# A change to a kernel

A Trainium2 kernel in raw Bass. Each change is traced through the code before it is run; then its result is given, and at the end why.

## The inputs

From the reference program:

~~~python
kernel_name = 'mk_gnn_resnorm_d2_gnn_r8_e57a64'
~~~

The reference program's inputs, by name, type and shape:

~~~text
x: float32 [12500, 64]
src: int32 [400000]
dst: int32 [400000]
L0_gnn_W1: float32 [128, 64]
L0_gnn_b1: float32 [64]
L0_gnn_W2: float32 [64, 64]
L0_gnn_b2: float32 [64]
L1_gnn_W: float32 [64, 256]
L1_gnn_att_src: float32 [1, 4, 64]
L1_gnn_att_dst: float32 [1, 4, 64]
L1_gnn_bias: float32 [64]
~~~

## The kernel

This version passes the check below. Parts that the changes do not touch are left out, as marked.

~~~python
import concourse.bass as bass
from concourse import mybir
from contextlib import ExitStack
N, E, D, H = 12500, 400000, 64, 4
P = 128
NB = -(-N // P)
LAST = N - (NB - 1) * P
TG = 8
GE = TG * P
GS = 8
TS = TG * GS
NT = E // P
NG = -(-E // GE)
NS = -(-NG // GS)
G = NS * GS
T = G * TG
EP = T * P
XW = D + 1 + H
UW = H * (D + 1)
YW = UW + H + 1
BIG = 2.0 ** 100
STEPS = G + NB - 1
PAST = GS + 3
BF = 3 * D
PADNODE = 1000000
NC = -(-NT // P)
RL = NT - (NC - 1) * P
NU = -(-NC // 4)
NCH = 7
BC = NB // NCH
LN_OPS = 7
EPS = 1e-5
def build(nc, x, src, dst, W1, b1, W2, b2, W, att_src, att_dst, bias, out, q_dram, x_dram, srcT_dram,
          dstT_dram, dst_dram):
    f32, i32, bf16 = mybir.dt.float32, mybir.dt.int32, mybir.dt.bfloat16
    ALU, ACT, AX = mybir.AluOpType, mybir.ActivationFunctionType, mybir.AxisListType
    ds = bass.ds
    ctx = ExitStack()
    with ctx:
        def sb(name, shape, dt=f32):
            return ctx.enter_context(nc.sbuf_tensor(name, shape, dt))
        def sem(name):
            return ctx.enter_context(nc.semaphore(name))
# ... lines 44 to 46 left out
        S = sb("S", [P, 4 * TG, P], bf16)
        ST = sb("ST", [P, TG, P], bf16)
        Y = sb("Y", [P, TG, YW])
# ... lines 50 to 56 left out
        edgeM = sb("edgeM", [P, 2 * TS, H])
# ... lines 58 to 60 left out
        identb = sb("identb", [P, P], bf16)
        iotaf = rowX[:, 0:P]
        iota = sb("iota", [P, P], bf16)
        blk = sb("blk", [P, NB])
        Bt = sb("Bt", [1, GS + G + 1], i32)
        rel = sb("rel", [P, TG], bf16)
        adst = sb("adst", [P, NB, H])
        adp = sb("adp", [P, NB, 3, H], bf16)
        Mx = sb("Mx", [P, NB, H])
        adx = sb("adx", [P, TG, H])
        zz = sb("zz", [P, 2, TG, H])
        lz = sb("lz", [P, 2, TG, H])
        dw = sb("dw", [P, TG, H])
        wb = sb("wb", [P, TG, H])
        nz = sb("nz", [P, 3, H])
        mnew = sb("mnew", [P, H])
        warm = sb("warm", [P, 2])
        dd = sb("dd", [P, 2, H])
        ee = sb("ee", [P, 2, H])
        Tm = sb("Tm", [P, H, D + 1])
# ... lines 81 to 99 left out
        pu = ctx.enter_context(nc.psum_tensor("pu", [P, 2 * 512], f32))
        ps = [ctx.enter_context(nc.psum_tensor(f"ps{i}", [P, 512], f32)) for i in range(6)]
# ... lines 102 to 104 left out
        acc = state[:, :].rearrange("p (b h d) -> p b h d", h=H, d=D + 1)
        g0 = big[:, 0:TS * BF].bitcast(bf16).rearrange("p (t k d) -> p t k d", k=3, d=D)
        g0r = big[:, 0:TS * BF].bitcast(bf16).rearrange("p (t d) -> p t d", d=BF)
        g1 = big[:, 0:2 * TS * XW].rearrange("p (t d) -> p t d", d=XW)
# ... lines 109 to 111 left out
        az2 = Yf[:, 2 * TG * D:3 * TG * D]
        h2 = Yf[:, 3 * TG * D:4 * TG * D]
        h2p = rowX[:, 0:3 * TG * D // 2].bitcast(bf16).rearrange("p (k c) -> p k c", k=3)
        h1T = rowA[:, 0:4 * P].rearrange("p (t e) -> p t e", e=P)
        Sf = S[:, 2 * TG:4 * TG, :].rearrange("p t n -> p (t n)").bitcast(f32).rearrange("p (t n) -> p t n", n=P)
# ... lines 117 to 123 left out
        s = {n: sem("s_" + n) for n in names}
        idx_in = [sem("idx_in0"), sem("idx_in1")]
        dst_in = [sem("dst_in0"), sem("dst_in1")]
        gath = [[sem(f"gath{l}{p}") for p in range(2)] for l in range(2)]
        row_in = sem("row_in")
        free_d = sem("free_d")
        gdone = sem("gdone")
        LAGS = [{"rel": 0, "S": 0, "stp0": 0, "stp1": 0, "sts0": 0, "sts1": 0, "z0": 0, "z1": 0, "az0": 0,
                 "az1": 0, "h0": 1, "h1": 1, "htp0": 1, "htp1": 1, "hts0": 1, "hts1": 1, "z2": 1, "az2": 1,
                 "h2": 2, "hi": 2, "rest": 2, "mid": 2, "lo": 2, "U": 3, "acc": 4},
                {"rel": 0, "S": 0, "stp0": 0, "stp1": 0, "sts0": 0, "sts1": 0, "ad": 1, "adx": 1, "zz": 1,
                 "lz": 1, "dw": 1, "w": 1, "sf0": 1, "sf1": 2, "y0": 2, "y1": 2, "U0": 2, "U1": 2, "nz": 3,
                 "nl": 3, "np": 3, "mnew": 3, "dd": 3, "e": 3, "mb": 3, "tm": 3, "old": 3, "acc": 3}]
        L = [{n: sem(f"l{l}_{n}") for n in LAGS[l]} for l in range(2)]
        class Turn:
            def __init__(self, eng, l, sn, r=0, b=0, tail=-1):
                self.eng, self.l, self.sn, self.r, self.b, self.tail = eng, l, sn, r, b, tail
                self.values = {}
            def has(self, lag):
                return lag > self.tail
            def after(self, stage, back):
                if back not in self.values:
                    value = self.sn + (PAST + 1 - back)
                    self.values[back] = value if isinstance(value, int) else self.eng.snap(value)
                self.eng.wait_ge(L[self.l][stage], self.values[back])
        class Past:
            def __init__(self, eng, name, n, top):
                self.eng, self.top = eng, top
                self.regs = [eng.alloc_register(f"{name}{j}") for j in range(n)]
                for x in self.regs:
                    eng.reg_mov(x, 0)
            def back(self, n):
                return self.eng.snap(self.regs[n - 1], min_val=0, max_val=self.top)
            def push(self, value):
                for a, b in zip(self.regs[::-1], self.regs[-2::-1]):
                    self.eng.reg_mov(a, b)
                self.eng.reg_mov(self.regs[0], value)
        def tails(eng, l, turn):
            for k in range(4 if l == 0 else 3):
                turn(Turn(eng, l, STEPS + k, tail=k))
        def prime(eng, l, names):
            for n in names.split():
                eng.sem_inc(L[l][n], PAST - LAGS[l][n])
        spl = sem("split")
        clean = sem("clean")
        dvs = sem("sg_chain")
        sgp, sgv = sem("sg_pe"), sem("sg_dve")
        lnv = sem("ln_dve")
# ... lines 172 to 179 left out
        def supers(eng, body):
            with eng.Fori(0, NS // 2) as q:
                body(q * 2, q, 0)
                body(q * 2 + 1, q, 1)
            if NS % 2:
                body(NS - 1, NS // 2, 0)
        def apart(eng):
            eng.sem_inc(idle, 1)
        def steps(eng, l, i, first, turn):
            apart(eng)
            with eng.Fori(0, GS) as r:
                g = i * GS + r
                b0 = eng.snap(first, min_val=0, max_val=NB - 1)
                b1 = eng.value_load(Bt[0:1, ds(g + (GS + 1), 1)], min_val=0, max_val=NB - 1)
                with eng.Fori(b0, b1 + 1) as b:
                    turn(Turn(eng, l, eng.snap(g + b), r, b))
                eng.reg_mov(first, b1)
        def first_block(eng, name):
            first = eng.alloc_register(name)
            eng.reg_mov(first, eng.value_load(Bt[0:1, GS:GS + 1], min_val=0, max_val=NB - 1))
            return first
        @block.sync
        def _(sp):
# ... lines 203 to 233 left out
            for l in range(2):
                def chunk(i, q, half):
                    sp.wait_ge(gdone, i + (l * NS + 1))
                    sp.dma_start(idx[:, half, :], srcT_dram[:, ds(i * TS, TS)]).then_inc(idx_in[half], 16)
                    sp.wait_ge(free_d, i + (l * NS + 1))
                    sp.dma_start(dstc[:, half, :], dstT_dram[:, ds(i * TS, TS)]).then_inc(dst_in[half], 16)
                    if l:
                        sp.wait_ge(sgv, i * 4 + 1)
                        for h in range(H):
                            sp.dma_start(rowD[h * GS:(h + 1) * GS, :],
                                         dst_dram[ds(i * (GS * GE), GS * GE)].rearrange("(g e) -> g e", g=GS)
                                         ).then_inc(row_in, 16)
# ... lines 246 to 248 left out
                if l == 0:
                    sp.wait_ge(tab1["v"], 2 * (NB // 2) + 1)
                    sp.dma_start(x_dram.rearrange("(b p) d -> p b d", p=P), x1).then_inc(x_out, 16)
            sp.wait_ge(L[1]["acc"], STEPS + PAST)
            for h in range(H):
                sp.dma_start(wf[(h % 2) * D:(h % 2 + 1) * D, h // 2, :], W[:, h * D:(h + 1) * D]
# ... lines 255 to 262 left out
        def _(pool):
            nc.gpsimd.iota(iotaf[:, :], [[1, P]], base=0, channel_multiplier=0,
                           allow_small_or_imprecise_dtypes=True).then_inc(s["cst"], 1)
            nc.gpsimd.iota(blk[:, :], [[P, NB]], base=0, channel_multiplier=0,
                           allow_small_or_imprecise_dtypes=True).then_inc(s["cst"], 1)
            nc.gpsimd.memset(ident[:, :], 0.0).then_inc(s["idn"], 1)
            pool.wait_ge(s["idn"], 1)
            nc.gpsimd.affine_select(out=ident[:, :], in_=ident[:, :], compare_op=ALU.not_equal, fill=1.0,
                                    base=0, pattern=[[-1, P]], channel_multiplier=1).then_inc(s["idn"], 1)
            for l in range(2):
# ... lines 273 to 278 left out
                def gathers(i, q, half):
                    n = q + 1 + (0 if l == 0 else (NS - NS // 2 if half == 0 else NS // 2))
                    pool.wait_ge(idx_in[half], n * 16)
                    gone = pool.value_load(Bt[0:1, ds(i * GS, 1)], min_val=0, max_val=NB - 1)
                    pool.wait_ge(L[l]["y1" if l else "z1"], i * GS + gone + (PAST - GS))
                    apart(pool)
                    for t in range(TS):
                        o = (g1 if l else g0r)[:, half * TS + t, :]
                        nc.gpsimd.indirect_dma_start(
                            o, None, x_dram if l else q_dram,
                            bass.IndirectOffsetOnAxis(ap=idx[:, half, t:t + 1], axis=0)
                        ).then_inc(gath[l][half], 16)
                supers(pool, gathers)
        @block.vector
        def _(dve):
            v = nc.vector
            count = [0]
            def link(ins):
                count[0] += 1
                ins.then_inc(vch, 1)
                dve.wait_ge(vch, count[0])
# ... lines 300 to 333 left out
            link(v.tensor_copy(b2p[:, 1, :], b2r[:, 1, :]))
            v.tensor_tensor(b2p[:, 2, :], b2r[:, 1, :], b2p[:, 1, :], ALU.subtract).then_inc(s["b2"], 1)
            dve.wait_ge(s["cst"], 2)
            dve.wait_ge(s["idn"], 2)
            link(v.tensor_copy(iota[:, :], iotaf[:, :]))
            v.tensor_copy(identb[:, :], ident[:, :]).then_inc(s["idb"], 1)
            with dve.Fori(0, NB // 2) as k:
                dve.wait_ge(tab0["m"], k + 1)
# ... lines 342 to 344 left out
                def part(n):
                    return pq[:, ds(k * 2, 2), n, :]
                def split(n, ins):
                    ins.then_inc(spl, 1)
                    dve.wait_ge(spl, k * 3 + n)
                split(1, v.tensor_copy(part(0), pv))
                split(2, v.tensor_tensor(res, pv, part(0), ALU.subtract))
                split(3, v.tensor_copy(part(1), res))
                v.tensor_tensor(part(2), res, part(1), ALU.subtract).then_inc(tab0["v"], 1)
            def hv(ap, h):
                return ap[:, h * 4:(h + 1) * 4, :]
            def onehot(k, half, buf):
                k.after("S", 1)
                v.tensor_scalar(rel[:, :], dstc[:, half, ds(k.r * TG, TG)], blk[:, ds(k.b, 1)], None,
                                ALU.subtract).then_inc(L[k.l]["rel"], 1)
                k.after("rel", 0)
                v.tensor_tensor(S[:, ds(buf, TG), :], iota[:, :].unsqueeze(1).to_broadcast([P, TG, P]),
                                rel[:, :].unsqueeze(2).to_broadcast([P, TG, P]),
                                ALU.is_equal).then_inc(L[k.l]["S"], 1)
            blocks = Past(dve, "block", 4, NB - 1)
            def turn0(half):
                m = L[0]
                def turn(k):
                    if k.has(4):
                        b = blocks.back(4 - max(k.tail, 0))
                        k.after("U", 4)
                        k.after("acc", 5)
                        v.tensor_tensor(x0[:, ds(b, 1), :], x0[:, ds(b, 1), :],
                                        ps[6][:, 0:D].unsqueeze(1), ALU.add).then_inc(m["acc"], 1)
                    if k.has(0):
                        onehot(k, half, (k.sn % 4) * TG)
                    if k.has(2):
                        k.after("az2", 2)
                        if k.tail >= 0:
                            k.after("lo", 3)
                        v.tensor_tensor(h2, ps[7][:, :], az2, ALU.max).then_inc(m["h2"], 1)
                    if k.has(1):
                        for h in range(2):
                            k.after(f"az{h}", 1)
                            v.tensor_tensor(hv(h1, h), ps[4 + h][:, 0:256].rearrange("p (t d) -> p t d", d=D),
                                            hv(az1, h), ALU.max).then_inc(m[f"h{h}"], 1)
                    if k.has(2):
                        k.after("hi", 2)
                        v.tensor_tensor(h2, h2, h2p[:, 0, :], ALU.subtract).then_inc(m["rest"], 1)
                        k.after("mid", 2)
                        v.tensor_tensor(h2p[:, 2, :], h2, h2p[:, 1, :], ALU.subtract).then_inc(m["lo"], 1)
                    if k.has(0):
                        blocks.push(k.b)
                return turn
            first0 = first_block(dve, "first0")
            def steps0(i, q, half):
                dve.wait_ge(dst_in[half], (q + 1) * 16)
                steps(dve, 0, i, first0, turn0(half))
                dve.sem_inc(free_d, 1)
            prime(dve, 0, "rel S h0 h1 h2 rest lo acc")
            dve.sem_inc(free_d, 2)
            for n in (2, 3, 4, 5, 6, 7):
# ... lines 402 to 407 left out
            tails(dve, 0, turn0(0))
            dve.wait_ge(L[0]["acc"], STEPS + PAST)
            link(v.memset(x1[:, :, D:D + 1], 1.0))
            def norm(first, y, o):
                base = first
                with dve.Fori(0, NCH) as c:
# ... lines 414 to 417 left out
                    def lk(ins):
                        k[0] += 1
                        ins.then_inc(lnv, 1)
                        dve.wait_ge(lnv, c * LN_OPS + (base * NCH * LN_OPS + k[0]))
# ... lines 422 to 425 left out
                    lk(v.tensor_reduce(vv, ln_t, AX.X, ALU.add))
                    v.tensor_scalar(vv, vv, 1.0 / D, EPS, ALU.mult, ALU.add).then_inc(lna, 1)
                    dve.wait_ge(lna, c * 2 + (base * 2 * NCH + 2))
                    apart(dve)
# ... lines 430 to 432 left out
            with dve.Fori(0, NB // 2) as k:
# ... lines 434 to 436 left out
                pv = ps[5][:, 0:4 * H].rearrange("p (b c) -> p b c", b=2)
                v.tensor_copy(x1[:, ds(k * 2, 2), D + 1:XW], pv[:, :, 0:H]).then_inc(tab1["v"], 1)
                v.tensor_copy(adst[:, ds(k * 2, 2), :], pv[:, :, H:2 * H]).then_inc(tab1["v"], 1)
            dve.wait_ge(tab1["v"], 2 * (NB // 2) + 1)
            link(v.tensor_copy(adp[:, :, 0, :], adst[:, :, :]))
            link(v.tensor_tensor(Mx[:, :, :], adst[:, :, :], adp[:, :, 0, :], ALU.subtract))
            link(v.tensor_copy(adp[:, :, 1, :], Mx[:, :, :]))
            link(v.tensor_tensor(adp[:, :, 2, :], Mx[:, :, :], adp[:, :, 1, :], ALU.subtract))
            link(v.tensor_tensor(Mx[:, :, :], x1[:, :, D + 1:XW], adst[:, :, :], ALU.add))
            link(v.scalar_tensor_tensor(Mx[:, :, :], Mx[:, :, :], 0.2, Mx[:, :, :], ALU.mult, ALU.max))
            for h in range(H):
                link(v.tensor_copy(acc[:, :, h, :], x1[:, :, 0:D + 1]))
            link(v.memset(S[:, :, :], 0.0))
            link(v.memset(rowR[:, 0:1], -BIG))
            link(v.memset(rowR[:, GE:GE + 1], -BIG))
            link(v.memset(ps[2][:, :], 0.0))
            link(v.memset(ps[6][:, :], 0.0))
            link(v.memset(ps[7][:, :], 0.0))
            link(v.memset(Y[:, :, :], 0.0))
            link(v.memset(mnew[:, :], 0.0))
            link(v.memset(warm[:, :], 0.0))
            link(v.memset(wb[:, :, :], 0.0))
            prime(dve, 1, "rel S adx zz lz dw y0 y1 nz nl np mnew dd old acc")
            dve.sem_inc(clean, 1)
            def maxima(i, q, half):
                def lk(n, ins):
                    ins.then_inc(dvs, 1)
                    dve.wait_ge(dvs, i * 8 + n)
                dve.wait_ge(row_in, i * (16 * H) + 16 * H)
                lk(1, v.tensor_tensor(rowR[:, 1:GE], rowD[:, 1:GE], rowD[:, 0:GE - 1], ALU.not_equal))
                lk(2, v.tensor_scalar(rowR[:, 1:GE], rowR[:, 1:GE], -BIG, None, ALU.mult))
                dve.wait_ge(gath[1][half], q * (16 * TS) + 16 * TS)
                dve.sem_inc(gdone, 1)
                gt = g1[:, half * TS:(half + 1) * TS, D + 1:XW].rearrange("p (g j) h -> p j h g", j=TG)
                for h in range(H):
                    a = v.tensor_copy(edgeA[:, :, h * GS:(h + 1) * GS], gt[:, :, h, :])
                a.then_inc(sgv, 1)
                dve.wait_ge(sgp, i * 2 + 1)
                for h in range(2):
                    lk(3 + h, v.tensor_tensor_scan(rowF[:, h * 512:h * 512 + 512],
                                                   rowR[:, h * 512:h * 512 + 512], ps[3 + h][0:32, :],
                                                   -BIG if h == 0 else rowF[:, 511:512], ALU.add, ALU.max))
                rowM = rowD[:, :].bitcast(f32)
                v.tensor_tensor_scan(rowM[:, ::-1], rowR[:, 1:GE + 1][:, ::-1], rowF[:, ::-1],
                                     -BIG, ALU.add, ALU.max).then_inc(sgv, 1)
                dve.wait_ge(sgv, i * 4 + 3)
                v.tensor_scalar(rowF[0:GS, :], rowR[0:GS, 1:GE + 1], -1.0, None, ALU.is_lt).then_inc(sgv, 1)
                dve.wait_ge(sgp, i * 2 + 2)
                own = ds(half * TS, TS)
                pm = ps[5][:, 0:TG * 32].rearrange("p (j h g) -> p j h g", j=TG, h=H)
                for h in range(H):
                    a = v.tensor_copy(edgeM[:, own, h].rearrange("p (g j) -> p j g", j=TG), pm[:, :, h, :])
                lk(5, a)
                fl = ps[5][:, 256:256 + TG * GS].rearrange("p (j g) -> p j g", j=TG)
                lk(6, v.tensor_copy(edgeE[:, own, H].rearrange("p (g j) -> p j g", j=TG), fl))
                lk(7, v.tensor_tensor(edgeE[:, own, 0:H], edgeM[:, own, :],
                                      edgeE[:, own, H:H + 1].to_broadcast([P, TS, H]), ALU.mult))
                lk(8, v.tensor_scalar(edgeE[:, own, H].rearrange("p (g j) -> p j g", j=TG), fl, BIG, None,
                                      ALU.mult))
                dve.sem_inc(sgv, 1)
            tiles = Past(dve, "tile", 2, 2 * TS - TG)
            blocks1 = Past(dve, "blk", 3, NB - 1)
            def weigh(k, h, at):
                k.after(f"U{h}", 3)
                rows = slice(h * 4, h * 4 + 4)
                v.tensor_tensor(Y[:, rows, 0:UW].rearrange("p t (h d) -> p t h d", h=H),
                                g1[:, ds(at + h * 4, 4), 0:D + 1].unsqueeze(2).to_broadcast([P, 4, H, D + 1]),
                                wb[:, rows, :].unsqueeze(3).to_broadcast([P, 4, H, D + 1]),
                                ALU.mult).then_inc(L[1][f"y{h}"], 1)
            def turn1(half):
                m = L[1]
                def turn(k):
                    t = max(k.tail, 0)
                    if k.has(2):
                        at = tiles.back(2 - t)
                        k.after("w", 2)
                        weigh(k, 0, at)
                    if k.has(0):
                        k.after("sf1", 2)
                        onehot(k, half, (k.sn % 2) * TG)
                    if k.has(3):
                        b = blocks1.back(3 - t)
                        mb = Mx[:, ds(b, 1), :]
                        bank = ((k.sn + 1) % 2) * 512 + UW
                        k.after("U1", 3)
                        k.after("mb", 4)
                        v.tensor_tensor(nz[:, 0:1, :], pu[:, ds(bank, H)].unsqueeze(1), adst[:, ds(b, 1), :],
                                        ALU.add).then_inc(m["nz"], 1)
                        k.after("nz", 3)
                        v.scalar_tensor_tensor(nz[:, 1, :], nz[:, 0, :], 0.2, nz[:, 0, :], ALU.mult, ALU.max
                                               ).then_inc(m["nl"], 1)
                        k.after("nl", 3)
                        v.scalar_tensor_tensor(nz[:, 2, :], pu[:, ds(bank + H, 1)].to_broadcast([P, H]), -BIG,
                                               nz[:, 1, :], ALU.add, ALU.add).then_inc(m["np"], 1)
                        k.after("np", 3)
                        v.tensor_tensor(mnew[:, :].unsqueeze(1), nz[:, 2:3, :], mb, ALU.max
                                        ).then_inc(m["mnew"], 1)
                        k.after("mnew", 3)
                        v.tensor_tensor(dd[:, 0:1, :], mb, mnew[:, :].unsqueeze(1), ALU.subtract)
                        v.tensor_tensor(dd[:, 1, :], nz[:, 2, :], mnew[:, :], ALU.subtract).then_inc(m["dd"], 1)
                    if k.has(2):
                        weigh(k, 1, at)
                    if k.has(3):
                        ab = acc[:, ds(b, 1), :, :].rearrange("p b h d -> p (b h) d")
                        k.after("e", 3)
                        v.tensor_tensor(ab, ab, ee[:, 0, :].unsqueeze(2).to_broadcast([P, H, D + 1]), ALU.mult
                                        ).then_inc(m["old"], 1)
                        k.after("old", 3)
                        k.after("tm", 3)
                        v.tensor_tensor(ab, ab, Tm[:, :, :], ALU.add).then_inc(m["acc"], 1)
                    if k.has(1):
                        at = tiles.back(1)
                        k.after("ad", 1)
                        v.tensor_reduce(adx[:, :, :],
                                        ps[2][:, 0:TG * 3 * H].rearrange("p (t k h) -> p t h k", k=3, h=H),
                                        AX.X, ALU.add).then_inc(m["adx"], 1)
                        k.after("adx", 1)
                        v.tensor_tensor(zz[:, 0], g1[:, ds(at, TG), D + 1:XW], adx[:, :, :], ALU.add)
                        v.tensor_tensor(zz[:, 1], edgeM[:, ds(at, TG), :], adx[:, :, :], ALU.add
                                        ).then_inc(m["zz"], 1)
                        zf = zz[:, :, :, :].rearrange("p a t h -> p (a t h)")
                        k.after("zz", 1)
                        v.scalar_tensor_tensor(lz[:, :, :, :].rearrange("p a t h -> p (a t h)"), zf, 0.2, zf,
                                               ALU.mult, ALU.max).then_inc(m["lz"], 1)
                        k.after("lz", 1)
                        v.tensor_tensor(dw[:, :, :], lz[:, 0], lz[:, 1], ALU.subtract).then_inc(m["dw"], 1)
                    if k.has(0):
                        tiles.push(k.r * TG + half * TS)
                        blocks1.push(k.b)
                return turn
            first1 = first_block(dve, "first1")
            def steps1(i, q, half):
                maxima(i, q, half)
                dve.wait_ge(dst_in[half], (q + 1 + (NS - NS // 2 if half == 0 else NS // 2)) * 16)
                steps(dve, 1, i, first1, turn1(half))
                dve.sem_inc(free_d, 1)
            supers(dve, steps1)
            tails(dve, 1, turn1(0))
            dve.wait_ge(L[1]["acc"], STEPS + PAST)
            link(v.tensor_scalar(Mx[:, :, :], acc[:, :, :, D], 1e-16, None, ALU.add))
            link(v.reciprocal(Mx[:, :, :], Mx[:, :, :]))
            link(v.tensor_scalar(Mx[:, :, :], Mx[:, :, :], 1.0 / H, None, ALU.mult))
            link(v.memset(ones[:, :], 1.0))
            o2 = Y[:, 0:2, 0:H * D].rearrange("p t (h d) -> p t h d", h=H)
            with dve.Fori(0, NB // 2) as k:
# ... lines 582 to 588 left out
                v.tensor_tensor(x1[:, ds(k * 2, 2), 0:D], x1[:, ds(k * 2, 2), 0:D],
                                ps[6][:, 0:2 * D].rearrange("p (b d) -> p b d", b=2), ALU.add).then_inc(fin["v"], 1)
            dve.wait_ge(fin["v"], NB // 2 + 1)
            norm(1, lambda c: x1[:, ds(c * BC, BC), 0:D], lambda c: x1[:, ds(c * BC, BC), 0:D])
        @block.tensor
        def _(pe):
# ... lines 595 to 608 left out
            with pe.Fori(0, NB // 2) as k:
                pe.wait_ge(tab0["st"], k + 1)
                for j in range(2):
                    last = t_.transpose(ps[4][0:D + 1, j * P:j * P + P], st2[:, j, :], ident[:, :])
                last.then_inc(tab0["tp"], 1)
                pe.wait_ge(tab0["tc"], k + 1)
                pe.wait_ge(tab0["v"], k + 1)
                for j in range(2):
                    last = t_.matmul(ps[5][:, j * 2 * D:(j + 1) * 2 * D], stT[:, j, :], w1[:, :],
                                     start=True, stop=True)
                last.then_inc(tab0["m"], 1)
            pe.wait_ge(s["bt"], 2)
            def transposes(k, buf):
                k.after("S", 0)
                for h in range(2):
                    k.after(f"sts{h}", 1)
                    o = ps[h][:, 0:2 * P].bitcast(bf16)
                    for t in range(4):
                        last = t_.transpose(o[:, t * P:t * P + P], S[:, ds(buf + (h * 4 + t), 1), :]
                                            .rearrange("p a n -> p (a n)"), identb[:, :])
                    last.then_inc(L[k.l][f"stp{h}"], 1)
            def turn0(half):
                m = L[0]
                def turn(k):
                    if k.has(0):
                        transposes(k, (k.sn % 4) * TG)
                    if k.has(3):
                        buf = ((k.sn + 1) % 4) * TG
                        k.after("lo", 3)
                        k.after("acc", 4)
                        for t in range(TG):
                            for j in range(3):
                                last = t_.matmul(ps[6][:, 0:D],
                                                 S[:, ds(buf + t, 1), :].rearrange("p a n -> p (a n)"),
                                                 h2p[:, j, t * D:t * D + D], start=(t + j == 0),
                                                 stop=(t == TG - 1 and j == 2))
                        last.then_inc(m["U"], 1)
                    if k.has(1):
                        for h in range(2):
                            k.after(f"h{h}", 1)
                            k.after(f"hts{h}", 2)
                            for j in range(2):
                                last = t_.transpose(ps[2 + h][:, j * P:j * P + P],
                                                    h1[:, h * 4 + 2 * j:h * 4 + 2 * j + 2, :]
                                                    .rearrange("p t d -> p (t d)"), ident[:, :])
                            last.then_inc(m[f"htp{h}"], 1)
                    if k.has(0):
                        for h in range(2):
                            k.after(f"sts{h}", 0)
                            for j in range(3):
                                t_.matmul(ps[4 + h][:, 0:256], identb[:, :],
                                          g0[:, ds(k.r * TG + (half * TS + 4 * h), 4), j, :], start=(j == 0),
                                          stop=False, skip_group_check=True)
                            for t in range(4):
                                for j in range(3):
                                    last = t_.matmul(ps[4 + h][:, t * D:t * D + D], ST[:, h * 4 + t, :],
                                                     pq[:, ds(k.b, 1), j, 0:D], start=False,
                                                     stop=(t == 3 and j == 2), skip_group_check=True)
                            last.then_inc(m[f"z{h}"], 1)
                    if k.has(1):
                        k.after("h2", 2)
                        t_.matmul(ps[7][:, :], onesb[:, :], b2q[:, :], start=True, stop=False,
                                  skip_group_check=True)
                        for j in range(4):
                            if j % 2 == 0:
                                k.after(f"hts{j // 2}", 1)
                            last = t_.matmul(ps[7][:, j * P:j * P + P], h1T[:, j, :], w2d[:, :], start=False,
                                             stop=(j == 3), skip_group_check=True)
                        last.then_inc(m["z2"], 1)
                return turn
            first0 = first_block(pe, "pe_first0")
            def steps0(i, q, half):
                pe.wait_ge(gath[0][half], q * (16 * TS) + 16 * TS)
                pe.sem_inc(gdone, 1)
                steps(pe, 0, i, first0, turn0(half))
# ... lines 684 to 701 left out
            def turns(i):
                pe.wait_ge(sgv, i * 4 + 2)
                apart(pe)
                for j in range(TG):
                    last = t_.transpose(ps[3 + j // 4][0:32, (j % 4) * P:(j % 4) * P + P], edgeA[:, j, :], ident[:, :])
                last.then_inc(sgp, 1)
                rowM = rowD[:, :].bitcast(f32)
                pe.wait_ge(sgv, i * 4 + 4)
                apart(pe)
                for j in range(TG):
                    t_.transpose(ps[5][:, j * 32:j * 32 + 32], rowM[:, j * P:(j + 1) * P], ident[0:32, 0:32])
                for j in range(TG):
                    last = t_.transpose(ps[5][:, 256 + j * GS:256 + j * GS + GS],
                                        rowF[0:GS, j * P:(j + 1) * P], ident[0:GS, 0:GS])
                last.then_inc(sgp, 1)
            def sums(k, h):
                k.after(f"sf{h}", 2)
                k.after(f"y{h}", 2)
                for t in range(h * 4, h * 4 + 4):
                    last = t_.matmul(pu[:, ds((k.sn % 2) * 512, YW)], Sf[:, t, :], Y[:, t, :], start=(t == 0),
                                     stop=(t == 7))
                last.then_inc(L[1][f"U{h}"], 1)
            def turn(k):
                if k.has(1):
                    k.after("adx", 2)
                    for h in range(2):
                        k.after(f"sts{h}", 1)
                        for t in range(h * 4, h * 4 + 4):
                            last = t_.matmul(ps[2][:, t * 3 * H:(t + 1) * 3 * H], ST[:, t, :],
                                             adp[:, ds(pe_blocks.back(1), 1), :, :]
                                             .rearrange("p b k h -> p (b k h)"), start=True, stop=True)
                    last.then_inc(L[1]["ad"], 1)
                if k.has(2):
                    k.after("acc", 4)
                    sums(k, 0)
                if k.has(0):
                    transposes(k, (k.sn % 2) * TG)
                if k.has(2):
                    sums(k, 1)
                if k.has(0):
                    pe_blocks.push(k.b)
            pe_blocks = Past(pe, "pe_block", 1, NB - 1)
            first1 = first_block(pe, "pe_first1")
            def steps1(i, q, half):
                turns(i)
                steps(pe, 1, i, first1, turn)
            prime(pe, 1, "stp0 stp1 ad U0 U1")
            pe.wait_ge(clean, 2)
            supers(pe, steps1)
            tails(pe, 1, turn)
            pe.wait_ge(s["wf"], 16 * (H + 1))
            with pe.Fori(0, NB // 2) as k:
                pe.wait_ge(fin["st"], k + 1)
                for j in range(2):
                    for u in range(2):
                        last = t_.transpose(ps[4][:, (j * 2 + u) * P:(j * 2 + u + 1) * P],
                                            Y[:, j, u * P:u * P + P], ident[:, :])
                last.then_inc(fin["tp"], 1)
# ... lines 760 to 768 left out
        def _(act):
# ... lines 770 to 781 left out
            for k, table in enumerate((srcT, dstT)):
                for q in range(NU):
                    act.wait_ge(s["rt"], k * NU + q + 1)
                    n = min(4 * P, NT - q * 4 * P)
                    a_.copy(table[:, q * 4 * P:q * 4 * P + n], ps[(k * NU + q) % 2][:, 0:n]).then_inc(s["rc"], 1)
            def copied(m, rows):
                with act.Fori(0, NB // 2) as k:
                    act.wait_ge(m["tp"], k + 1)
                    a_.copy(stT[0:rows, :, :], ps[4][0:rows, 0:2 * P].rearrange("p (a b) -> p a b", a=2)
                            ).then_inc(m["tc"], 1)
            copied(tab0, D + 1)
            act.wait_ge(s["bt"], 2)
            def to_sbuf(k):
                for h in range(2):
                    k.after(f"stp{h}", 0)
                    a_.copy(ST[:, h * 4:h * 4 + 4, :],
                            ps[h][:, 0:2 * P].bitcast(bf16).rearrange("p (t n) -> p t n", t=4)
                            ).then_inc(L[k.l][f"sts{h}"], 1)
            def turn0(k):
                m = L[0]
                if k.has(0):
                    to_sbuf(k)
                if k.has(2):
                    k.after("U", 3)
                    k.after("h2", 2)
                    a_.copy(h2p[:, 0, :], h2).then_inc(m["hi"], 1)
                if k.has(1):
                    for h in range(2):
                        k.after(f"htp{h}", 1)
                        a_.copy(h1T[:, h * 2:h * 2 + 2, :], ps[2 + h][:, 0:2 * P].rearrange("p (t n) -> p t n", t=2)
                                ).then_inc(m[f"hts{h}"], 1)
                if k.has(2):
                    k.after("rest", 2)
                    a_.copy(h2p[:, 1, :], h2).then_inc(m["mid"], 1)
                if k.has(0):
                    for h in range(2):
                        k.after(f"z{h}", 0)
                        a_.mul(az1[:, h * 4:h * 4 + 4, :],
                               ps[4 + h][:, 0:256].rearrange("p (t d) -> p t d", d=D), 0.01
                               ).then_inc(m[f"az{h}"], 1)
                if k.has(1):
                    k.after("z2", 1)
                    a_.mul(az2, ps[7][:, :], 0.01).then_inc(m["az2"], 1)
            first0 = first_block(act, "act_first0")
            def steps0(i, q, half):
                steps(act, 0, i, first0, turn0)
# ... lines 828 to 831 left out
            def roots(base):
                with act.Fori(0, NCH) as c:
                    act.wait_ge(lna, c * 2 + (base * 2 * NCH + 1))
                    vv = var[:, ds(c * BC, BC)]
                    a_.activation(vv, vv, ACT.Sqrt).then_inc(lna, 1)
            roots(0)
            copied(tab1, D)
            act_tiles = Past(act, "act_tile", 2, 2 * TS - TG)
            act_blocks = Past(act, "act_block", 3, NB - 1)
            def ends(k, h, back):
                k.after(f"U{h}", back + 1)
                at = act_tiles.back(back - max(k.tail, 0))
                a_.copy(Y[:, h * 4:h * 4 + 4, UW:YW], edgeE[:, ds(at + h * 4, 4), :])
                a_.copy(Sf[:, h * 4:h * 4 + 4, :], S[:, ds(((k.sn + back) % 2) * TG + 4 * h, 4), :]
                        ).then_inc(L[1][f"sf{h}"], 1)
            def turn1(half):
                m = L[1]
                def turn(k):
                    if k.has(2):
                        ends(k, 1, 2)
                    if k.has(3):
                        k.after("dd", 3)
                        a_.activation(ee[:, :, :], dd[:, :, :], ACT.Exp).then_inc(m["e"], 1)
                        b = act_blocks.back(3 - max(k.tail, 0))
                        a_.copy(Mx[:, ds(b, 1), :], mnew[:, :].unsqueeze(1)).then_inc(m["mb"], 1)
                        k.after("e", 3)
                        for h in range(H):
                            a = a_.activation(Tm[:, h, :], pu[:, ds(((k.sn + 1) % 2) * 512 + h * (D + 1), D + 1)],
                                              ACT.Copy, scale=ee[:, 1, h:h + 1])
                        a.then_inc(m["tm"], 1)
                    if k.has(1):
                        ends(k, 0, 1)
                    if k.has(0):
                        to_sbuf(k)
                    if k.has(1):
                        k.after("dw", 1)
                        a_.activation(wb[:, :, :], dw[:, :, :], ACT.Exp).then_inc(m["w"], 1)
                    if k.has(0):
                        act_tiles.push(k.r * TG + half * TS)
                        act_blocks.push(k.b)
                return turn
            first1 = first_block(act, "act_first1")
            def steps1(i, q, half):
                a_.activation(warm[:, 1:2], warm[:, 0:1], ACT.Exp)
                steps(act, 1, i, first1, turn1(half))
            prime(act, 1, "sts0 sts1 w sf0 sf1 e mb tm")
            act.wait_ge(clean, 2)
            act.wait_ge(sgv, 5)
            supers(act, steps1)
            tails(act, 1, turn1(0))
            with act.Fori(0, NB // 2) as k:
                act.wait_ge(fin["tp"], k + 1)
                a_.copy(Sf[:, 0:4, :], ps[4][:, :].rearrange("p (t n) -> p t n", t=4)).then_inc(fin["tc"], 1)
            roots(1)
_IN = ["x", "src", "dst", "L0_gnn_W1", "L0_gnn_b1", "L0_gnn_W2", "L0_gnn_b2", "L1_gnn_W", "L1_gnn_att_src",
       "L1_gnn_att_dst", "L1_gnn_bias"]
def kernel(**inputs):
# ... lines 889 to 895 left out
    for name in _IN:
        a = _np.ascontiguousarray(inputs[name])
        arrays["in_" + name] = a
        args.append(nc.dram_tensor("in_" + name, a.shape, _mybir.dt.from_np(a.dtype), kind="ExternalInput").ap())
    args.append(nc.dram_tensor("out_0", (N, D), f32, kind="ExternalOutput").ap())
    for name, shape, dt in (("q_dram", (NB * P, BF), _mybir.dt.bfloat16), ("x_dram", (NB * P, XW), f32),
                            ("srcT_dram", (P, T), i32), ("dstT_dram", (P, T), f32), ("dst_dram", (EP,), i32)):
        args.append(nc.dram_tensor(name, shape, dt, kind="Internal").ap())
# ... lines 904 to 907 left out
~~~

## The check

Each version is built for the chip and then run in the instruction-level simulator with its race detector on. The run must end, and the outputs must be finite and agree with the reference within bounds. A version can fail by a data race, a semaphore race, a deadlock, NaN or inf, wrong values, a read of memory that it has not written, or a refusal by the build. The simulator fills memory that was never written with NaN and refuses most reads of bytes that still belong to an earlier tile.

## Change 1, to the kernel above

~~~diff
--- before.py
+++ after.py
@@ -130,10 +130,10 @@
         gdone = sem("gdone")
         LAGS = [{"rel": 0, "S": 0, "stp0": 0, "stp1": 0, "sts0": 0, "sts1": 0, "z0": 0, "z1": 0, "az0": 0,
                  "az1": 0, "h0": 1, "h1": 1, "htp0": 1, "htp1": 1, "hts0": 1, "hts1": 1, "z2": 1, "az2": 1,
-                 "h2": 2, "hi": 2, "rest": 2, "mid": 2, "lo": 2, "U": 3, "acc": 4},
-                {"rel": 0, "S": 0, "stp0": 0, "stp1": 0, "sts0": 0, "sts1": 0, "ad": 1, "adx": 1, "zz": 1,
+                 "h2": 2, "hi": 2, "rest": 2, "mid": 2, "lo": 3, "U": 3, "acc": 4},
+                {"rel": 0, "S": 0, "stp0": 0, "stp1": 0, "sts0": 0, "sts1": 0, "ad": 0, "adx": 1, "zz": 1,
                  "lz": 1, "dw": 1, "w": 1, "sf0": 1, "sf1": 2, "y0": 2, "y1": 2, "U0": 2, "U1": 2, "nz": 3,
-                 "nl": 3, "np": 3, "mnew": 3, "dd": 3, "e": 3, "mb": 3, "tm": 3, "old": 3, "acc": 3}]
+                 "nl": 3, "np": 3, "mnew": 3, "dd": 3, "e": 3, "mb": 3, "tm": 3, "old": 3, "acc": 4}]
         L = [{n: sem(f"l{l}_{n}") for n in LAGS[l]} for l in range(2)]
         class Turn:
             def __init__(self, eng, l, sn, r=0, b=0, tail=-1):
@@ -159,7 +159,7 @@
                     self.eng.reg_mov(a, b)
                 self.eng.reg_mov(self.regs[0], value)
         def tails(eng, l, turn):
-            for k in range(4 if l == 0 else 3):
+            for k in range(4):
                 turn(Turn(eng, l, STEPS + k, tail=k))
         def prime(eng, l, names):
             for n in names.split():
@@ -371,23 +371,23 @@
                         k.after("acc", 5)
                         v.tensor_tensor(x0[:, ds(b, 1), :], x0[:, ds(b, 1), :],
                                         ps[6][:, 0:D].unsqueeze(1), ALU.add).then_inc(m["acc"], 1)
+                    if k.has(3):
+                        k.after("mid", 3)
+                        v.tensor_tensor(h2p[:, 2, :], h2, h2p[:, 1, :], ALU.subtract).then_inc(m["lo"], 1)
                     if k.has(0):
                         onehot(k, half, (k.sn % 4) * TG)
-                    if k.has(2):
-                        k.after("az2", 2)
-                        if k.tail >= 0:
-                            k.after("lo", 3)
-                        v.tensor_tensor(h2, ps[7][:, :], az2, ALU.max).then_inc(m["h2"], 1)
+                    elif k.has(3):
+                        k.after("lo", 3)
                     if k.has(1):
                         for h in range(2):
                             k.after(f"az{h}", 1)
                             v.tensor_tensor(hv(h1, h), ps[4 + h][:, 0:256].rearrange("p (t d) -> p t d", d=D),
                                             hv(az1, h), ALU.max).then_inc(m[f"h{h}"], 1)
                     if k.has(2):
+                        k.after("az2", 2)
+                        v.tensor_tensor(h2, ps[7][:, :], az2, ALU.max).then_inc(m["h2"], 1)
                         k.after("hi", 2)
                         v.tensor_tensor(h2, h2, h2p[:, 0, :], ALU.subtract).then_inc(m["rest"], 1)
-                        k.after("mid", 2)
-                        v.tensor_tensor(h2p[:, 2, :], h2, h2p[:, 1, :], ALU.subtract).then_inc(m["lo"], 1)
                     if k.has(0):
                         blocks.push(k.b)
                 return turn
@@ -495,7 +495,7 @@
                                       ALU.mult))
                 dve.sem_inc(sgv, 1)
             tiles = Past(dve, "tile", 2, 2 * TS - TG)
-            blocks1 = Past(dve, "blk", 3, NB - 1)
+            blocks1 = Past(dve, "blk", 4, NB - 1)
             def weigh(k, h, at):
                 k.after(f"U{h}", 3)
                 rows = slice(h * 4, h * 4 + 4)
@@ -511,6 +511,26 @@
                         at = tiles.back(2 - t)
                         k.after("w", 2)
                         weigh(k, 0, at)
+                    if k.has(4):
+                        ab = acc[:, ds(blocks1.back(4 - t), 1), :, :].rearrange("p b h d -> p (b h) d")
+                        k.after("tm", 4)
+                        v.tensor_tensor(ab, ab, Tm[:, :, :], ALU.add).then_inc(m["acc"], 1)
+                    if k.has(1):
+                        here = tiles.back(1)
+                        k.after("ad", 1)
+                        v.tensor_reduce(adx[:, :, :],
+                                        ps[2][:, 0:TG * 3 * H].rearrange("p (t k h) -> p t h k", k=3, h=H),
+                                        AX.X, ALU.add).then_inc(m["adx"], 1)
+                        k.after("adx", 1)
+                        v.tensor_tensor(zz[:, 0], g1[:, ds(here, TG), D + 1:XW], adx[:, :, :], ALU.add)
+                        v.tensor_tensor(zz[:, 1], edgeM[:, ds(here, TG), :], adx[:, :, :], ALU.add
+                                        ).then_inc(m["zz"], 1)
+                        zf = zz[:, :, :, :].rearrange("p a t h -> p (a t h)")
+                        k.after("zz", 1)
+                        v.scalar_tensor_tensor(lz[:, :, :, :].rearrange("p a t h -> p (a t h)"), zf, 0.2, zf,
+                                               ALU.mult, ALU.max).then_inc(m["lz"], 1)
+                        k.after("lz", 1)
+                        v.tensor_tensor(dw[:, :, :], lz[:, 0], lz[:, 1], ALU.subtract).then_inc(m["dw"], 1)
                     if k.has(0):
                         k.after("sf1", 2)
                         onehot(k, half, (k.sn % 2) * TG)
@@ -541,25 +561,6 @@
                         k.after("e", 3)
                         v.tensor_tensor(ab, ab, ee[:, 0, :].unsqueeze(2).to_broadcast([P, H, D + 1]), ALU.mult
                                         ).then_inc(m["old"], 1)
-                        k.after("old", 3)
-                        k.after("tm", 3)
-                        v.tensor_tensor(ab, ab, Tm[:, :, :], ALU.add).then_inc(m["acc"], 1)
-                    if k.has(1):
-                        at = tiles.back(1)
-                        k.after("ad", 1)
-                        v.tensor_reduce(adx[:, :, :],
-                                        ps[2][:, 0:TG * 3 * H].rearrange("p (t k h) -> p t h k", k=3, h=H),
-                                        AX.X, ALU.add).then_inc(m["adx"], 1)
-                        k.after("adx", 1)
-                        v.tensor_tensor(zz[:, 0], g1[:, ds(at, TG), D + 1:XW], adx[:, :, :], ALU.add)
-                        v.tensor_tensor(zz[:, 1], edgeM[:, ds(at, TG), :], adx[:, :, :], ALU.add
-                                        ).then_inc(m["zz"], 1)
-                        zf = zz[:, :, :, :].rearrange("p a t h -> p (a t h)")
-                        k.after("zz", 1)
-                        v.scalar_tensor_tensor(lz[:, :, :, :].rearrange("p a t h -> p (a t h)"), zf, 0.2, zf,
-                                               ALU.mult, ALU.max).then_inc(m["lz"], 1)
-                        k.after("lz", 1)
-                        v.tensor_tensor(dw[:, :, :], lz[:, 0], lz[:, 1], ALU.subtract).then_inc(m["dw"], 1)
                     if k.has(0):
                         tiles.push(k.r * TG + half * TS)
                         blocks1.push(k.b)
@@ -620,29 +621,29 @@
             pe.wait_ge(s["bt"], 2)
             def transposes(k, buf):
                 k.after("S", 0)
+                hot = S[:, ds(buf, TG), :]
                 for h in range(2):
                     k.after(f"sts{h}", 1)
                     o = ps[h][:, 0:2 * P].bitcast(bf16)
                     for t in range(4):
-                        last = t_.transpose(o[:, t * P:t * P + P], S[:, ds(buf + (h * 4 + t), 1), :]
-                                            .rearrange("p a n -> p (a n)"), identb[:, :])
+                        last = t_.transpose(o[:, t * P:t * P + P], hot[:, h * 4 + t, :], identb[:, :])
                     last.then_inc(L[k.l][f"stp{h}"], 1)
             def turn0(half):
                 m = L[0]
                 def turn(k):
-                    if k.has(0):
-                        transposes(k, (k.sn % 4) * TG)
                     if k.has(3):
                         buf = ((k.sn + 1) % 4) * TG
+                        hot = S[:, ds(buf, TG), :]
                         k.after("lo", 3)
-                        k.after("acc", 4)
                         for t in range(TG):
                             for j in range(3):
                                 last = t_.matmul(ps[6][:, 0:D],
-                                                 S[:, ds(buf + t, 1), :].rearrange("p a n -> p (a n)"),
+                                                 hot[:, t, :],
                                                  h2p[:, j, t * D:t * D + D], start=(t + j == 0),
                                                  stop=(t == TG - 1 and j == 2))
                         last.then_inc(m["U"], 1)
+                    if k.has(0):
+                        transposes(k, (k.sn % 4) * TG)
                     if k.has(1):
                         for h in range(2):
                             k.after(f"h{h}", 1)
@@ -722,25 +723,22 @@
                                      stop=(t == 7))
                 last.then_inc(L[1][f"U{h}"], 1)
             def turn(k):
-                if k.has(1):
-                    k.after("adx", 2)
-                    for h in range(2):
-                        k.after(f"sts{h}", 1)
-                        for t in range(h * 4, h * 4 + 4):
-                            last = t_.matmul(ps[2][:, t * 3 * H:(t + 1) * 3 * H], ST[:, t, :],
-                                             adp[:, ds(pe_blocks.back(1), 1), :, :]
-                                             .rearrange("p b k h -> p (b k h)"), start=True, stop=True)
-                    last.then_inc(L[1]["ad"], 1)
                 if k.has(2):
-                    k.after("acc", 4)
+                    k.after("tm", 4)
                     sums(k, 0)
                 if k.has(0):
                     transposes(k, (k.sn % 2) * TG)
+                if k.has(0):
+                    dests = adp[:, ds(k.b, 1), :, :].rearrange("p b k h -> p (b k h)")
+                    k.after("adx", 1)
+                    for h in range(2):
+                        k.after(f"sts{h}", 0)
+                        for t in range(h * 4, h * 4 + 4):
+                            last = t_.matmul(ps[2][:, t * 3 * H:(t + 1) * 3 * H], ST[:, t, :], dests,
+                                             start=True, stop=True)
+                    last.then_inc(L[1]["ad"], 1)
                 if k.has(2):
                     sums(k, 1)
-                if k.has(0):
-                    pe_blocks.push(k.b)
-            pe_blocks = Past(pe, "pe_block", 1, NB - 1)
             first1 = first_block(pe, "pe_first1")
             def steps1(i, q, half):
                 turns(i)
@@ -849,23 +847,24 @@
                 def turn(k):
                     if k.has(2):
                         ends(k, 1, 2)
+                    if k.has(1):
+                        ends(k, 0, 1)
                     if k.has(3):
                         k.after("dd", 3)
                         a_.activation(ee[:, :, :], dd[:, :, :], ACT.Exp).then_inc(m["e"], 1)
                         b = act_blocks.back(3 - max(k.tail, 0))
                         a_.copy(Mx[:, ds(b, 1), :], mnew[:, :].unsqueeze(1)).then_inc(m["mb"], 1)
-                        k.after("e", 3)
+                    if k.has(0):
+                        to_sbuf(k)
+                    if k.has(1):
+                        k.after("y1", 2)
+                        a_.activation(wb[:, :, :], dw[:, :, :], ACT.Exp).then_inc(m["w"], 1)
+                    if k.has(3):
+                        k.after("old", 3)
                         for h in range(H):
                             a = a_.activation(Tm[:, h, :], pu[:, ds(((k.sn + 1) % 2) * 512 + h * (D + 1), D + 1)],
                                               ACT.Copy, scale=ee[:, 1, h:h + 1])
                         a.then_inc(m["tm"], 1)
-                    if k.has(1):
-                        ends(k, 0, 1)
-                    if k.has(0):
-                        to_sbuf(k)
-                    if k.has(1):
-                        k.after("dw", 1)
-                        a_.activation(wb[:, :, :], dw[:, :, :], ACT.Exp).then_inc(m["w"], 1)
                     if k.has(0):
                         act_tiles.push(k.r * TG + half * TS)
                         act_blocks.push(k.b)
~~~

### Trace

**Step 1. Hunks.**
1. `LAGS`: layer 0 `lo` 2→3; layer 1 `ad` 1→0 and `acc` 3→4.
2. `tails`: four tail turns for both layers.
3. DVE layer 0: `lo` moves to the next turn's start, `h2` after `h0`/`h1`, a tail-only wait on `lo`. Touches `h2`, `h2p[:,2]`, `ps[7]`.
4. `blocks1` holds 4 entries.
5. DVE layer 1: `acc` add (reads `Tm`) and the `adx`…`dw` chain move ahead of `onehot`.
6. The old places of these are removed.
7. PE: `hot` slices of `S`; layer 0 `U` before transposes, wait on `acc` dropped.
8. PE layer 1: `ad` in its own turn on `k.b`, `ps[2]`, `ST`, `adp`; `sums` waits `tm`, not `acc`; `pe_blocks` gone.
9. ACT layer 1: `ends(k, 0, 1)` earlier, `w` waits `y1`, `Tm` waits `old`.

**Step 2. Counting rule.** `prime` gives PAST − lag, with PAST = 11. After turn t a stage of lag n holds 11 − n + t + 1. `after(stage, back)` asks sn + 12 − back. So back = lag means the same turn and back = lag + 1 the previous turn. With a run in every turn up to STEPS + lag − 1, each stage ends at STEPS + 11. For layer 1 `acc` at lag 4 that needs tails k = 0..3, which `range(4)` gives; the final wait `STEPS + PAST` is met exactly.

**Step 3. Layer 0, `lo`.** `k.after("mid", 3)` is mid of turn sn−1. Turn 5: `lo` reads `h2` left by `rest` of turn 4 and `h2p[:,1]` from `mid` of turn 4. Can `h2` be overwritten first? The `h2` write comes later on the same DVE queue, after `onehot`'s `k.after("rel", 0)`, or in a tail after the added `k.after("lo", 3)`. Closed. Does `lo` overwrite `h2p[:,2]` under PE? `hi` of turn 4 waits `U` with back 3, the same turn, and `mid` follows it on ACT. Closed.

**Step 4. `ps[6]` without `acc`.** `U` of turn 5 waits `lo` of turn 5. DVE issues `acc` of turn 5 before `lo`; the Trainium skill says VectorE's queue is strict FIFO and that a held or next op waits on the pipeline to empty, so `lo`'s increment follows the `acc` read of `ps[6]`. S slots: at turn 5 `U` reads slot 2, `onehot` writes slot 1; slot 2 is rewritten in turn 6 after `k.after("U", 4)`. Good.

**Step 5. Layer 0 cycle?** Turn 5: DVE acc, lo, S, h, h2, (hi), rest. PE U(lo), stp(S), htp(h), z(sts), z2(h2, hts). ACT sts(stp), hi(U, h2), hts(htp), mid(rest), az(z), az2(z2). Each wait points to an earlier point of another list; no cycle.

**Step 6. Layer 0, turn 0.** `lo` now reads `h2` before any turn wrote it. `h2` is `Yf[:, 3*TG*D:4*TG*D]`; the initialisation near `for n in (2, 3, 4, 5, 6, 7)` is left out, so this cannot be settled from printed lines. Since `az2`, in the same `Yf`, was already read at turn 0, a clearing of that area is plausible.

**Step 7. `hot`.** `S[:, ds(buf, TG), :]` has buf up to 24 of 32, then `[:, t, :]` gives [128, 128] bf16, the same operand as before. Legal.

**Step 8. Layer 1 `ad`.** Turn 5: PE waits `adx` back 1 (turn 5, DVE has read `ps[2]` of step 4), then `sts` back 0 and writes `ps[2]` for step 5. DVE in turn 6 waits `ad` back 1, turn 5. `ST` is rewritten in turn 6 after `stp` of turn 6, which PE issues after `ad` of turn 5; the Trainium skill says MATMULs complete in program order. Closed by `k.after(f"stp{h}", 0)`. The block is `k.b`, the step's own.

**Step 9. `pu`.** Turn 5 reads bank 0 (sn+1 even), PE writes bank 1. In turn 6 PE writes bank 0 after `tm` back 4, turn 5. `tm` waits `old` of turn 5, after DVE's `nz` and `np` reads. No bank conflict.

**Step 10. `wb`, `dw`, `ee`.** `w` waits `y1` back 2, the same turn; both `weigh` reads and the `dw` write precede it on DVE. The next `dw` write follows `k.after("w", 2)`. `Tm` reads `ee` as a scale after `old`, which itself waited `e`: the dropped `e` wait is covered. `Tm` is overwritten after `old` of the turn, and the `acc` read of the previous `Tm` precedes `old` on DVE.

**Step 11. Layer 1 cycle?** Turn 5: DVE y0, acc, adx..dw, S(sf1), nz..dd, y1, old(e). PE U0(y0), stp(S), ad(adx, sts), U1(y1, sf1). ACT sf1, sf0(U0), e(dd), mb, sts(stp), w(y1), tm(old). Acyclic. Register depth: `blocks1.back(4 - t)` runs 4, 4, 3, 2, 1 to the last tail, which fits four entries.

**Step 12. Who writes `Tm` before its first read?** Turn 0, DVE: `k.after("tm", 4)` asks 0 + 12 − 4 = 8; ACT's `prime(act, 1, "... tm")` gives 11 − 3 = 8. The wait passes with no `Tm` activation run. Then `v.tensor_tensor(ab, ab, Tm[:, :, :], ALU.add)` executes, since `k.has(4)` holds for tail −1. Previously this add asked `tm` back 3, that is 9, so ACT had filled `Tm` in turn 0.

Is `Tm` cleared? The layer 1 preparation is printed in full: `S`, `rowR`, `ps[2]`, `ps[6]`, `ps[7]`, `Y`, `mnew`, `warm`, `wb`. `Tm` is absent. It is its own allocation, `sb("Tm", [P, H, D + 1])`, and its only printed writer is the ACT activation. The diff adds no memset.

**Step 13. Consequence.** The ACT write in turn 0 waits `old` of turn 0, which DVE issues after this add, so on every schedule the add reads unfilled `Tm`, NaN in the simulator. `blocks1.back(4)` is the register zeroed by `Past`, so `acc` block 0 becomes NaN. Later `old` multiplies and `acc` adds keep it NaN; the final `reciprocal` carries it to the output rows 0..127. An earlier layer 0 write to `Tm` in left-out lines would be needed to avoid this; no printed line shows one.

**Step 14. Weighing.** Waits, slots and banks hold by steps 3 to 11. The `h2` question of step 6 rests on unseen lines. The first-turn read of `Tm` is certain by the printed code and independent of the schedule. The forecast is that the run ends with NaN from `acc` block 0, rather than a race or a deadlock.

Verdict before the run: it produces NaN or inf (chance of passing: 14 in 100).

### Result

The version read memory that it had not written, or went out of bounds.

~~~text
RuntimeError: Attempt to read data for sbuf tensor Tm (id: 38) accessed memory that's uninitialized
~~~

## Trying a fix

Steps 12 and 13 found this fault: the `Tm` that the message names is read by the hoisted `acc` add when its `tm` wait asks 8 and the prime already gives 8. A repair needs zeros in `Tm` before `clean`; the preparation beside `wb` supplies them.

~~~diff
--- before.py
+++ after.py
@@ -457,4 +457,5 @@
             link(v.memset(warm[:, :], 0.0))
             link(v.memset(wb[:, :, :], 0.0))
+            link(v.memset(Tm[:, :, :], 0.0))
             prime(dve, 1, "rel S adx zz lz dw y0 y1 nz nl np mnew dd old acc")
             dve.sem_inc(clean, 1)
~~~

The first add now adds zero to block 0, and ACT overwrites `Tm` only after `old` of turn 0, so the memset is ordered before both. `link` recounts `vch` by itself, and no allocation grows. The other moved reads have filled sources: `dw` precedes `y1`, and `ps[2]` is cleared. What remains is a race or a wrong value that the early stop hid; the waits recounted through the tails show none. Chance of passing: 88 in 100.

The patched version passed the check.

The pass confirms that the cleared `Tm` cures the fault: the warm-up add now reads zeros, and every hunk of the change stays. The memset adds no wait inside the turns, and the printed code shows no second place to mend. The run tested the hunks together, so it proves no single hunk alone, and the patched version was not run on a chip.

The try's "needs zeros in `Tm` before `clean`" is too strict: leaving out the add of turn 0 would also end the read of unfilled `Tm`, and the memset has to come before that add, not as such before `clean`. Its sentence on the other moved reads leaves out `h2` and `h2p[:, 1, :]`, which `lo` reads in turn 0; their first filling is not printed, so for these the try rests on left-out lines.

## Why change 1 failed

A prime stands for a run that did not take place, so a wait that priming alone meets orders its reader after no run of that stage. The rule comes from the code's counts. In the passing kernel the add stood after `k.after("tm", 3)`, which asks 9 in turn 0, one above the prime, and so followed the first fill.

On a chip (not run) the same add would put whatever `Tm` holds into `acc` block 0, and no later printed line clears it (`old` only scales it), so the result would depend on leftover bytes.

The trace in hindsight. Step 12 decided it, and its counts hold. The cause was reached, but the way it shows was not. Step 13, "`acc` block 0 becomes NaN", and step 14, "the run ends with NaN from `acc` block 0", are false, and so is the spread to output rows 0..127 that step 13 adds: the simulator refused the read, so no NaN was carried on.

Step 12's list covers only the layer 1 preparation: PE and ACT wait for `clean` at 2, and only one increment of it is printed, so another part of the preparation stands in left-out lines. The message, not that list, settles that `Tm` had not been filled.

Step 6 rested on left-out lines and a guess about `h2`. The stop came at a layer 1 buffer, after the layer 0 turns, and the patch that passed does not concern `h2`, so that doubt closes for the simulator.

Step 4 cites the Trainium skill too widely: its page "VectorE: DVE Perf Modes" says that a next op that is not held starts earlier, so of the two reasons only the strict FIFO order supports what that step says of `acc` and `lo`.

To carry over. When a consumer in a primed software pipeline is moved to a later turn and its wait's back grows, check whether priming alone now meets its first waits. If it does, the buffer must already hold values that the warm-up runs can use without harm, such as the zeros here, or those runs must be left out.
